# A change to a kernel

A Trainium2 kernel in raw Bass. Each change is traced through the code before it is run; then its result is given, and at the end why.

## The inputs

The reference program's inputs, by name, type and shape:

~~~text
L0_attn_x: float32 [4, 1024, 256]
L0_attn_mask: bool [512, 512]
L0_attn_Wq: float32 [256, 256]
L0_attn_Wk: float32 [256, 256]
L0_attn_Wv: float32 [256, 256]
L0_attn_Wout: float32 [256, 256]
L0_ffn_gate_w: float32 [10, 256]
L0_ffn_gate_b: float32 [10]
L0_ffn_expert_w: float32 [8, 256, 256]
L0_ffn_expert_b: float32 [8, 256]
L1_attn_Wq: float32 [256, 256]
L1_attn_Wk: float32 [16, 256]
L1_attn_Wv: float32 [16, 256]
L1_ffn_w_freq_real: float32 [256, 256]
L1_ffn_w_freq_imag: float32 [256, 256]
L1_ffn_bias: float32 [256]
~~~

## The kernel

This version passes the check below. Parts that the changes do not touch are left out, as marked.

~~~python
from contextlib import ExitStack
import numpy as np
import concourse.bass as bass
from concourse import mybir
F32 = mybir.dt.float32
BF16 = mybir.dt.bfloat16
U32 = mybir.dt.uint32
F32R = mybir.dt.float32r
ALU = mybir.AluOpType
ACT = mybir.ActivationFunctionType
AX = mybir.AxisListType
P = 128
B, S, D, H = 4, 1024, 256, 16
DH = D // H
KC = D // P
TILES = B * S // P
CHUNK = 4
CHUNKS = TILES // CHUNK
CT = CHUNK * P
HG = 4
GROUPS = B * H // HG
GF = HG * DH
HALVES = 2 * GROUPS
HQ = S // 2
KT = S // P
QT = HQ // P
PARTS = 2
Q_PARTS = (0, 0, 1)
K_PARTS = (0, 1, 0)
ROWS = len(Q_PARTS) * DH
ROW_TILE = 64
HPS = HG // 2
VW = 32
BLOCK = 32
EXPERTS, NULLS = 8, 2
GATES = EXPERTS + NULLS
# ... lines 37 to 39 left out
def ge(engine, semaphore, value):
    if isinstance(value, int) and value <= 0:
        return
    engine.wait_ge(semaphore, value)
# ... lines 44 to 49 left out
    def __init__(self, engine, semaphore):
        self.engine, self.semaphore, self.base, self.count = engine, semaphore, 0, 0
# ... lines 52 to 55 left out
def chunk_loop(engine, body, first, last=CHUNKS - 1, chain=None, per_chunk=0):
    lead, loops = 1, (CHUNKS - 4) // 2
    for c in range(first, lead):
        body(0, c)
    before = chain.count if chain else 0
    with engine.Fori(0, loops) as J:
        if chain:
            chain.base, chain.count = J * (2 * per_chunk), before
        body(J, lead)
        body(J, lead + 1)
        assert not chain or chain.count == before + 2 * per_chunk, (chain.count, before)
    if chain:
        chain.base = (loops - 1) * 2 * per_chunk
    for c in range(lead + 2 * loops, last + 1):
        body(0, c)
def on(J, u, by=0):
    return not isinstance(J, int) or 0 <= u + by < CHUNKS
class Memory:
    def __init__(self, nc, ctx):
        def sb(name, shape, dt=F32):
            return ctx.enter_context(nc.sbuf_tensor(name, shape, dt))
        self.x = sb("x_res", [P, TILES, D])
        self.z = sb("z_res", [P, GROUPS, KT, GF])
        self.v = sb("v_res", [P, GROUPS, KT, GF])
        self.mean = sb("mean_first", [P, TILES])
        self.rstd = sb("rstd_first", [P, TILES])
        self.q_stack = sb("q_stack", [P, 4, HPS, HQ], F32R)
        self.k_stack = sb("k_stack", [P, 2, HPS, S], F32R)
        self.v_group = sb("v_group", [P, 2, KT, HG, VW])
        self.scratch = sb("scratch", [P, SCRATCH])
        self.ident = sb("ident", [P, P])
        self.wout = sb("wout", [P, KC, D])
        self.wq1 = sb("wq1", [P, KC, D])
        self.wk1 = sb("wk1", [P, KC, DH])
        self.wv1 = sb("wv1", [P, KC, DH])
        self.gate_w = sb("gate_w_sb", [P, KC, GATES])
        self.gate_b = sb("gate_b_sb", [P, GATES])
        self.expert_w = sb("expert_w_sb", [P, KC, EXPERTS, D])
        self.expert_b = sb("expert_b_sb", [EXPERTS, D])
        self.index = sb("index_row", [P, EXPERTS])
        self.fold = sb("fold", [P, KC, D])
        self.eps = sb("eps_col", [P, CHUNK])
        self.minus_half = sb("minus_half", [P, CHUNK])
        self.minus_one = sb("minus_one", [P, CHUNK])
        self.per_word = sb("per_word", [P, CHUNK])
        self.zeros = sb("zeros", [P, BLOCK])
        self.minus_max = sb("minus_max", [P, 2, BLOCK])
        self.psum = ctx.enter_context(nc.psum_tensor("psum", [P, 8, 512], F32))
class Loads:
    def __init__(self, nc, ctx):
        def sem(name):
            return ctx.enter_context(nc.semaphore(name))
        self.x_first = [sem("x_loaded0"), sem("x_loaded1")]
        self.x_rest = sem("x_loaded_rest")
        self.projection, self.dft, self.rest = sem("proj_w_loaded"), sem("dft_loaded"), sem("rest_loaded")
        self.ones_set, self.ones_stored = sem("ones_set"), sem("ones_stored")
        self.n_projection = self.n_rest = 0
        self.n_dft = 16 * 5
# ... lines 114 to 117 left out
def setup(nc, m, io, loads, ones_dram):
    with ExitStack() as ctx:
        block = ctx.enter_context(nc.Block())
        @block.sync
        def _(sp):
            for c in range(2):
                load_x(sp, m, io, c, loads.x_first[c])
            sp.wait_ge(loads.ones_set, 1)
            sp.dma_start(ones_dram, m.k_stack[ROWS:ROWS + PARTS, :, :, :].bitcast(F32).rearrange(
                "s g h t -> s (g h t)")).then_inc(loads.ones_stored, 16)
        @block.scalar
        def _(act):
            act.dma_start(m.ident[:, :], io["ident"]).then_inc(loads.projection, 16)
            for dst, name in ((m.wq0, "wq0"), (m.wk0, "wk0"), (m.wv0, "wv0")):
                act.dma_start(dst[:, :, :], chunked(io[name])).then_inc(loads.projection, 16)
            loads.n_projection = 16 * 4
        @block.vector
        def _(dve):
# ... lines 136 to 141 left out
            dve.memset(m.k_stack[32:64, :, :, :].bitcast(F32), 1.0).then_inc(loads.ones_set, 1)
        @block.gpsimd
        def _(pool):
            pool.memset(m.k_stack[96:128, :, :, :].bitcast(F32), 1.0)
def load_x(sp, m, io, c, semaphore):
    x_view = io["x"].rearrange("(t p) d -> p t d", p=P)
    sp.dma_start(m.x[:, c * CHUNK:(c + 1) * CHUNK, :], x_view[:, c * CHUNK:(c + 1) * CHUNK, :]).then_inc(semaphore, 16)
def load_later_weights(sp, m, io, loads):
    rest = [(m.gate_b[:, :], io["gate_b"]),
            (m.index[:, :], io["index"]), (m.expert_b[:, :], io["expert_b"])]
    for dst, name in ((m.wout, "wout"), (m.wq1, "wq1"), (m.wk1, "wk1"), (m.wv1, "wv1"), (m.gate_w, "gate_w")):
        rest.append((dst[:, :, :], chunked(io[name])))
    experts = io["expert_w"].rearrange("e (c p) n -> p c e n", p=P)
    rest += [(m.expert_w[:, c, :, :], experts[:, c, :, :]) for c in range(KC)]
    for dst, src in rest:
        sp.dma_start(dst, src).then_inc(loads.rest, 16)
        loads.n_rest += 16
def load_filter(sp, m, io, loads):
    for dst, name in zip(dft_views(m), ("dft_cos", "dft_sin", "dft_minus_cos", "w_real", "w_imag")):
        sp.dma_start(dst, chunked(io[name])).then_inc(loads.dft, 16)
class Stacks:
    EARLY_HALVES = 2
    def __init__(self, nc, ctx, m, layer, q_dram, k_dram):
        self.m, self.shared, self.q_dram, self.k_dram = m, layer == 1, q_dram, k_dram
        self.q_loaded = [ctx.enter_context(nc.semaphore(f"q_loaded{i}_{layer}")) for i in range(4)]
        self.k_loaded = [ctx.enter_context(nc.semaphore(f"k_loaded{i}_{layer}")) for i in range(2)]
        self.ones_loaded = ctx.enter_context(nc.semaphore(f"ones_loaded_{layer}"))
        self.stored = [ctx.enter_context(nc.semaphore(f"{name}_stored_{layer}")) for name in "qk"]
# ... lines 170 to 172 left out
    def load_q(self, sp, J, r):
        slot, qh = r % 4, r % 2
        src = self.of_group(self.q_dram, 2 * J + r // 2)[:, :, :, :, qh * HQ:(qh + 1) * HQ]
        for side in range(2):
            for j, part in enumerate(Q_PARTS):
                at = side * ROW_TILE + j * DH
                sp.dma_start(self.m.q_stack[at:at + DH, slot, :, :].bitcast(F32),
                             src[:, part, side, :, :]).then_inc(self.q_loaded[slot], 16)
    def load_k(self, sp, J, r):
        slot = r % 2
        if self.shared:
            b = (2 * J + r) // (GROUPS // B)
            src = self.k_dram[bass.ds(b, 1), :, :, :].rearrange("o s (h d) t -> d (o s) h t", h=1)
        else:
            src = self.of_group(self.k_dram, 2 * J + r)
        for side in range(2):
            for j, part in enumerate(K_PARTS):
                if self.shared:
                    one = src[:, part, :, :].to_broadcast([DH, HPS, S])
                else:
# ... lines 193 to 209 stand in the diff
    xt_full, xt_ready = sem("xt_full"), sem("xt_ready")
    v_full, v_copied = sem("v_full"), sem("v_copied")
    full = [sem("q_full"), sem("k_full")]
    high = [sem("q_high"), sem("k_high")]
    low = [sem("q_low"), sem("k_low")]
    stored = stacks.stored
# ... lines 216 to 218 left out
    W = CHUNK * D
# ... lines 220 to 222 left out
    parts = [cut((2 + i * PARTS) * W, W * PARTS).bitcast(F32R).rearrange(
# ... lines 224 to 226 left out
    var = ctx.enter_context(nc.sbuf_tensor(f"var_{layer}", [P, CHUNK], F32))
    rstd = ctx.enter_context(nc.sbuf_tensor(f"rstd_{layer}", [P, 2, CHUNK], F32))
    dve_chain, pool_chain = Chain(nc.vector, dve_steps), Chain(nc.gpsimd, pool_steps)
    EARLY = 2 if shared else 0
# ... lines 231 to 236 left out
    def sync(sp):
        def body(J, u):
            if not on(J, u):
                return
            c, _, b, qh = at(J, u)
            for i, dram in enumerate((stacks.q_dram, stacks.k_dram)):
                sp.wait_ge(low[i], c + 1)
                dst = dram[bass.ds(b, 1), :, :, qh * CT:(qh + 1) * CT]
                if i == 1 and shared:
                    sp.dma_start(dst.rearrange("o s r t -> r (o s) t"),
                                 parts[i][0:KR, :, 0, :].bitcast(F32)).then_inc(stored[i], 16)
# ... lines 248 to 253 stand in the diff
                stacks.load_q(sp, 0, 0)
                stacks.load_k(sp, 0, 0)
            if isinstance(c, int) and c == CHUNKS - 2:
                stacks.load_q(sp, 0, 1)
        if loads:
            for c in range(2, CHUNKS):
                load_x(sp, m, io, c, loads.x_rest)
            load_later_weights(sp, m, io, loads)
        if shared:
            for side in range(2):
# ... lines 264 to 270 stand in the diff
    def gpsimd(pool, part="rest"):
        def body(J, u):
            if not on(J, u, 2):
                return
            c, nxt = 2 * J + u, u % 2
            pool.wait_ge(stats_ready, c + 3)
            pool_chain.then(pool.tensor_tensor(var[:, :], mv[:, nxt, :, 1], m.eps[:, :], ALU.add))
            pool.tensor_tensor(rstd[:, nxt, :], var[:, :], m.minus_half[:, :], ALU.pow).then_inc(rstd_ready, 1)
# ... lines 279 to 291 stand in the diff
                dve.wait_ge(rstd_ready, c + 2)
                ge(dve, xt_ready, c)
                for t in range(CHUNK):
                    ins = dve.tensor_scalar(xln[nxt][:, t, :], m.x[:, bass.ds((c + 1) * CHUNK + t, 1), :],
                                            mv[:, nxt, t, 0:1], rstd[:, nxt, t:t + 1], ALU.subtract, ALU.mult)
                ins.then_inc(xln_ready, 1)
# ... lines 298 to 303 stand in the diff
                    dve.wait_ge(sem, n)
                if loads and not isinstance(J, int):
                    dve.wait_ge(loads.x_rest, 16 * (CHUNKS - 2))
                for t in range(CHUNK):
                    ins = dve.bn_stats(bn[:, t, :], m.x[:, bass.ds((c + 2) * CHUNK + t, 1), :])
                dve_chain.then(ins, bare=True)
# ... lines 310 to 326 stand in the diff
            ge(act, stored[i], 16 * c)
            r = slice(0, rows[i])
            act.copy(parts[i][r, 0, 0:blocks[i], :], in_psum(i)).then_inc(high[i], 1)
        def body(J, u):
            c, par, b, qh = at(J, u)
            if on(J, u):
                take_high(0, c)
                take_high(1, c)
            if on(J, u, 1):
                act.wait_ge(xt_full, c + 2)
                ge(act, v_full, c)
                act.copy(xt[(u + 1) % 2], m.psum[:, XT_BANK:XT_BANK + 2, :]).then_inc(xt_ready, 1)
# ... lines 339 to 355 stand in the diff
            if on(J, u):
                pe.wait_ge(xt_ready, c + 1)
# ... lines 358 to 388 stand in the diff
            def _(pool):
                gpsimd(pool)
            @block.tensor
            def _(pe):
                tensor(pe)
            @block.scalar
            def _(act):
                scalar(act)
            @block.vector
            def _(dve):
                vector(dve)
            @block.sync
# ... lines 401 to 432 stand in the diff
        FOLD_BANK = S_BANK + 2
        def fold_step(pe, k):
            which, j, i, kc = k // 8, k // 4 % 2, k // 2 % 2, k % 2
            pairs = (((w_real, cos), (w_imag, sin)), ((w_real, sin), (w_imag, minus_cos)), ((a_t, cos), (nb_t, sin)))
            left, right = pairs[which][i]
            if k == 0:
                pe.wait_ge(loads.dft, loads.n_dft)
                pe.wait_ge(item_done, starts[HALVES - 1])
            if k == 8:
                pe.wait_ge(scaled, 1)
            if k == 16:
                pe.wait_ge(item_done, starts[HALVES - 1])
# ... lines 445 to 450 left out
        for where, count in zip(DRAIN, (1, 2, 1, 2, 2, 0, 1, 1, 1, 1, 2, 2) if loads else (0, 1, 1, 1, 1, 1, 1, 1, 1, 0, 0, 0)):
            FOLDS[where] = range(at + (0 if loads else 16), at + count + (0 if loads else 16))
            at += count
        def fold_copy(act, i):
            dst, scale = ((a_t, 1.0 / D), (nb_t, 1.0 / D), (m.fold[:, :, :], 1.0))[i]
# ... lines 456 to 462 left out
        def items(n):
            out = []
            for s in range(KT):
                second = s < KT // 2
                half = n + 1 if second else n + 2
                if 0 <= half < HALVES:
                    out += [(s, "unit", SIDE * side + QT * second + s % QT) for side in range(2)]
                if s == 2 and 0 <= n - 1 < HALVES:
# ... lines 471 to 476 stand in the diff
        starts, k = {}, 0
        for n in range(FIRST, LAST + 1):
            starts[n] = k
            k += len(items(n))
        FULL = len(items(LOOP_FROM))
        def start_of(J, r, per=PER):
# ... lines 483 to 489 stand in the diff
                if chain:
                    chain.base, chain.count = J * (per * per_period), before
                for r in range(LOOP_FROM, LOOP_FROM + per):
                    period(J, r)
                assert not chain or chain.count == before + per * per_period
            if chain:
                chain.base = (loops - 1) * per * per_period
            for n in range(LOOP_FROM + per * loops, LAST + 1):
                period(0, n)
# ... lines 499 to 502 left out
        def out_at(r):
            return [i for i, it in enumerate(items(r)) if it[1] == "out"][0]
        block = ctx.enter_context(nc.Block())
        @block.sync
        def _(sp):
            def period(J, r):
# ... lines 509 to 518 stand in the diff
                if not static or stacks.EARLY_HALVES <= n + 3 < HALVES:
                    stacks.load_q(sp, J, r + 3)
                if r % 2 == 0 and (not static or (n >= 2 and n // 2 + 1 < GROUPS)):
# ... lines 522 to 538 stand in the diff
        @block.gpsimd
        def _(pool):
            def v_copy(J, g):
                if shared:
                    b = (2 * J + g) // (GROUPS // B)
                    src = m.v[:, bass.ds(b * (GROUPS // B), 1), :, 0:DH].rearrange("p o t (h d) -> p (o t) h d", h=1)
                    src = src.to_broadcast([P, KT, HG, DH])
                else:
                    src = m.v[:, bass.ds(2 * J + g, 1), :, :].rearrange("p o t (h d) -> p (o t) h d", h=HG)
                pool.tensor_copy(m.v_group[:, g % 2, :, :, 0:DH], src).then_inc(v_ready, 1)
            def period(J, r):
                n = PER * J + r
                static = isinstance(J, int)
                if r % 2 == 0 and (not static or (n >= 2 and n // 2 + 1 < GROUPS)):
                    pool.wait_ge(pv_done, n * KT)
                    v_copy(J, r // 2 + 1)
# ... lines 555 to 566 stand in the diff
                loop(pool, period)
# ... lines 568 to 574 stand in the diff
                c, stage = FRONT_AT[n]
                if stage == 0:
                    done = GROUPS // B * 2 * (c // 2) + 2 * (GROUPS // B) - 1 + c % 2
                    pool.wait_ge(item_done, starts[done] + out_at(done) + 1)
                nxt["gpsimd"](pool, "front", c, stage)
            nxt["gpsimd"](pool, "early")
        @block.tensor
        def _(pe):
            def unit_half(J, unit, index, slot, half_r, kh):
                side, pair, t = unit // SIDE, unit // QT % HPS, unit % QT
                if kh == 0:
                    ge(pe, item_done, index - 1)
                if unit == 0 and kh == 0:
                    pe.wait_ge(q_loaded[half_r % 4], 96 * (J + half_r // 4 + 1))
                    pe.wait_ge(k_loaded[half_r // 2 % 2], 96 * (J + half_r // 4 + 1))
# ... lines 590 to 594 left out
                if kh == 1:
                    ins.then_inc(item_full, 1)
            def out_item(J, r, index, slot, half_r):
# ... lines 598 to 602 left out
                ins.then_inc(item_full, 1)
            def pv(J, r, s):
                n = PER * J + r
                pe.wait_ge(exp_done, n * (KT * HG) + HG * (s + 1))
# ... lines 607 to 614 left out
            def st(J, r, s, at):
                n = PER * J + r
                i, h = s * HG + at, HEAD_AT[at]
                if shared and r == 0 and i == 0:
                    pe.wait_ge(stacks.ones_loaded, 32)
                if i == 0:
                    pe.wait_ge(max_loaded[r % 2], MAX_LOADS * (2 * J + r // 2 + 1))
                bank, depth = st_ring(r, i)
                last = i - depth if i >= depth or depth > ST_BANKS else {0: -2, 1: -1, 2: -3}[i]
                if r == HALVES - 2 and i == KT * HG // 2:
                    pe.wait_ge(item_done, starts[HALVES - 1])
                ge(pe, exp_done, n * (KT * HG) + last + 1)
                rows = slice(h % 2 * ROW_TILE, h % 2 * ROW_TILE + ROWS + PARTS)
                pe.matmul(m.psum[:, bank, :],
                          m.k_stack[rows, r // 2 % 2, h // 2, s * P:(s + 1) * P],
                          m.q_stack[rows, r % 4, h // 2, :], start=True, stop=True).then_inc(st_full, 1)
            def fill(J, r, s, units, half_r):
                for _, _, unit, index, slot in units:
                    for kh in range(2):
                        unit_half(J, unit, index, slot, half_r, kh)
# ... lines 635 to 638 left out
            def period(J, r):
                on = 0 <= r < HALVES
                todo = ring(J, r)
                for s in range(KT):
# ... lines 643 to 647 left out
                    for side in range(2 if on else 0):
                        for kh in range(2):
                            if units:
                                _, _, unit, index, slot = units[side]
# ... lines 652 to 664 left out
                    if not shared and r == HALVES - 1 and s == 4:
                        assert starts[r] % 2 == 0
                        pe.wait_ge(item_done, starts[r] + 1)
# ... lines 668 to 672 left out
        def _(act):
            TURNS = 2
            def take_out(J, r):
                n = TURNS * J + r
                act.wait_ge(pv_done, n * KT)
                if not (isinstance(J, int) and n - 3 < 0):
                    act.wait_ge(item_done, start_of(J, r, TURNS) - 2 * FULL + out_at(LOOP_FROM) + 1
                                if not isinstance(J, int) else starts[n - 2] + out_at(n - 2) + 1)
                act.copy(zt[(r - 1) % 2], m.psum[:, PV_BANK, :]).then_inc(zt_ready, 1)
            def period(J, r):
# ... lines 683 to 689 left out
                for s in range(KT):
                    ge(act, pv_done, n * KT + s - P_SLOTS + 1)
                    for at, h in enumerate(HEAD_AT):
                        i = s * HG + at
                        act.wait_ge(st_full, n * (KT * HG) + i + 1)
# ... lines 695 to 699 left out
                        fold_copy(act, 0)
                    if shared and r == HALVES - 1 and s == 6:
                        fold_copy(act, 2)
                    if not shared and r == HALVES - 1 and s == 5:
                        nxt["scalar"](act, "turned")
                if not shared and r == HALVES - 1:
                    nxt["scalar"](act, "u")
                    nxt["scalar"](act, "weights")
                    fold_copy(act, 1)
            loop(act, period, per=TURNS)
        @block.vector
        def _(dve):
            chain = Chain(dve, dve_steps)
            def period(J, r):
                if not shared and r == HALVES:
                    nxt["vector"](dve, "early")
                for s, kind, unit, index, slot in ring(J, r):
                    banks = m.psum[:, S_BANK + 2 * slot:S_BANK + 2 * slot + 2, :]
                    dve.wait_ge(item_full, index + 1)
                    if kind == "unit":
                        par = (r + 1 if s < KT // 2 else r + 2) % 2
                        n = PER * J + r
                        dve.tensor_reduce(m.minus_max[:, par, unit:unit + 1], banks, AX.XY, ALU.max,
                                          negate=True).then_inc(item_done, 1)
# ... lines 724 to 730 stand in the diff
                        chain.then(dve.reciprocal(inverse[:, par, :], sums[:, :, DH]))
                        qh = (r - 1) % 2
                        g = 2 * J + (r - 1) // 2
                        dst = m.z[:, bass.ds(g, 1), qh * QT:(qh + 1) * QT, :].rearrange(
                            "p o t (h d) -> p (o t h) d", d=DH)
                        inv = inverse[:, par, :].rearrange("p (g o) -> p g o", o=1).to_broadcast([P, UNITS, DH])
                        dve.tensor_tensor(dst, sums[:, :, 0:DH], inv, ALU.mult).then_inc(item_done, 1)
                if shared and r == HALVES - 1:
                    dve.wait_ge(item_done, starts[r] + out_at(r) + 1)
                    nxt["vector"](dve, "early")
            loop(dve, period, chain, 1)
def mixture(nc, m, ctx):
    ZT_BANK, U_BANK, XT_BANK, GATE_BANK, E_BANK = 0, 1, 2, 3, 4
    PAIRS = TILES // 2
    SETS = EXPERTS // 2
    W = 2 * D
    NEXT_AT = {PAIRS - 2: -2, PAIRS - 1: -1}
    GATE_STEP = 16
    def sem(name):
        return ctx.enter_context(nc.semaphore(f"mix_{name}"))
# ... lines 751 to 781 left out
    def sb(name, shape):
        words = int(np.prod(shape[1:]))
# ... lines 784 to 797 left out
    index, real, kept, share = (sb(name, [P, 2, 2]) for name in ("index", "real", "kept", "share"))
# ... lines 799 to 802 left out
    dve_chain, pool_chain = Chain(nc.vector, dve_steps), Chain(nc.gpsimd, pool_steps)
# ... lines 804 to 807 left out
    def loop(engine, body, first, chain=None, per_pair=0):
        lead, loops = 2, (PAIRS - 6) // 2
        for p in range(first, lead):
            body(0, p)
        before = chain.count if chain else 0
        with engine.Fori(lead // 2, lead // 2 + loops) as J:
            if chain:
                chain.base, chain.count = (J - lead // 2) * (2 * per_pair), before
            body(J, 0)
            body(J, 1)
            assert not chain or chain.count == before + 2 * per_pair, (chain.count, before)
        if chain:
            chain.base = (loops - 1) * 2 * per_pair
        for p in range(lead + 2 * loops, PAIRS + 1):
            body(0, p)
    def on(J, r, by):
        return not isinstance(J, int) or 0 <= r + by < PAIRS
    def gpsimd(pool, part="rest", follow=None):
        def take_rstd(k, stats, ready, count):
            pool.wait_ge(stats, count)
# ... lines 828 to 832 left out
        def body(J, r):
            p = 2 * J + r
            if on(J, r, -1):
                take_rstd(1, y_stats, y_rstd, p)
            if on(J, r, 3):
                pair = p + 3
                b, qt = pair // (KT // 2), pair % (KT // 2) * 2
                ge(pool, zt_full, pair - 1)
                for t in range(2):
                    src = m.z[:, bass.ds(b * (GROUPS // B), GROUPS // B), bass.ds(qt + t, 1), :]
                    ins = pool.tensor_copy(zs[(r + 3) % 2][:, t, :].rearrange("p (g n) -> p g n", g=GROUPS // B),
                                           src.rearrange("p g o n -> p g (o n)"))
                ins.then_inc(zs_ready, 1)
            if on(J, r, 2):
                take_rstd(0, u_stats, u_rstd, p + 3)
            if on(J, r, 2):
                x_pair = m.x[:, bass.ds(2 * p + 4, 2), :]
                ge_bare(pool, u_normal, p + 3)
                pool.tensor_tensor(x_pair, x_pair, un, ALU.add).then_inc(u_added, 1)
                take_rstd(2, x1_stats, x1_rstd, p + 3)
            if on(J, r, -1):
                pool.wait_ge(y_normal, p)
                last = m.x[:, bass.ds(2 * (p - 1), 2), :]
                pool.tensor_tensor(last, last, yn, ALU.add).then_inc(y_added, 1)
            if isinstance(J, int) and p in NEXT_AT:
                follow["gpsimd"](pool, NEXT_AT[p])
# ... lines 859 to 863 left out
    def tensor(pe, part="rest"):
# ... lines 865 to 947 left out
    def scalar(act, part="rest"):
# ... lines 949 to 1018 left out
    def vector(dve, part="rest", follow=None):
# ... lines 1020 to 1022 left out
        def statistics(k, src, done):
            dve.bn_stats(bn[k][:, 0, :], src(0))
            step(dve.bn_stats(bn[k][:, 1, :], src(1)), bare=True)
            dve.bn_aggr(mv[k][:, 0, :], bn[k][:, 0, :])
            dve.bn_aggr(mv[k][:, 1, :], bn[k][:, 1, :]).then_inc(done, 1)
# ... lines 1028 to 1136 left out
def spectral(nc, m, ctx, io, out):
    XT_BANK, Y_BANK = 0, 4
    FRONTS = CHUNKS - 2
    LOW_ROW = 32
    G = GROUPS // B
    def sem(name):
        return ctx.enter_context(nc.semaphore(f"spec_{name}"))
# ... lines 1144 to 1147 left out
    res_ready, stored = sem("res_ready"), sem("stored")
    bias_cleared, bias_loaded = sem("bias_cleared"), sem("bias_loaded")
    dve_steps, pool_steps = sem("dve_steps"), sem("pool_steps")
    W = CHUNK * D
# ... lines 1152 to 1179 left out
    dve_chain, pool_chain = Chain(nc.vector, dve_steps), Chain(nc.gpsimd, pool_steps)
# ... lines 1181 to 1184 left out
    def gpsimd(pool, part="rest", c=None, stage=None):
# ... lines 1186 to 1283 left out
    def scalar(act):
        def copy_xt(c):
            act.wait_ge(xt_full, c + 1)
            ge(act, y_full, c - 1)
            act.copy(xt[c % 2], m.psum[:, XT_BANK + 2 * (c % 2):XT_BANK + 2 * (c % 2) + 2, :]).then_inc(xt_ready, 1)
# ... lines 1289 to 1302 left out
    def vector(dve, part="rest"):
        def statistics(k, par, src, done):
            for t in range(CHUNK):
                ins = dve.bn_stats(bn[k][:, par, t, :], src(t))
            dve_chain.then(ins)
            for t in range(CHUNK):
                ins = dve.bn_aggr(mv[k][:, par, t, :], bn[k][:, par, t, :])
            ins.then_inc(done, 1)
# ... lines 1311 to 1326 left out
        def y_part(c):
            dve.wait_ge(y_full, c + 1)
            bank = Y_BANK + 2 * (c % 2)
            statistics(2, c % 2, lambda t: m.psum[:, bank + t // 2, (t % 2) * D:(t % 2 + 1) * D], y_stats)
        def add(c):
            dve.wait_ge(y_normal, c + 1)
            dve.tensor_tensor(x_chunk(c), x_chunk(c), yn[c % 2], ALU.add).then_inc(res_ready, 1)
# ... lines 1334 to 1347 left out
    def sync(sp, part="rest"):
        if part == "bias":
            sp.wait_ge(bias_cleared, 1)
            for row in (0, LOW_ROW):
                sp.dma_start(bias[row:row + 1, :], io["bias"]).then_inc(bias_loaded, 16)
            return
        out_view = out.rearrange("(c t p) d -> c p t d", p=P, t=CHUNK)
        for c in range(CHUNKS):
            sp.wait_ge(res_ready, c + 1)
            sp.dma_start(out_view[c], x_chunk(c)).then_inc(stored, 16)
        sp.wait_ge(stored, 16 * CHUNKS)
    def run():
        with nc.Block() as block:
            @block.gpsimd
            def _(pool):
                gpsimd(pool)
            @block.tensor
            def _(pe):
                tensor(pe)
            @block.scalar
            def _(act):
                scalar(act)
            @block.vector
            def _(dve):
                vector(dve)
            @block.sync
            def _(sp):
                sync(sp)
    return {"gpsimd": gpsimd, "vector": vector, "sync": sync, "run": run}
def build(nc, io, out):
    q_dram = [nc.dram_tensor(f"q_parts{i}", [B, PARTS, D, S], F32).ap() for i in range(2)]
    k_dram = [nc.dram_tensor("k_parts0", [B, PARTS, D, S], F32).ap(),
              nc.dram_tensor("k_parts1", [B, PARTS, DH, S], F32).ap()]
    ones_dram = nc.dram_tensor("ones_rows", [PARTS, 2 * HPS * S], F32).ap()
    max_dram = nc.dram_tensor("max_parts", [2, PARTS, P, BLOCK], F32).ap()
    with ExitStack() as ctx:
# ... lines 1384 to 1402 stand in the diff
    angle = 2.0 * np.pi * (np.outer(n, n) % D) / D
    return {
        "dft_cos": np.cos(angle).astype(np.float32),
        "dft_sin": np.sin(angle).astype(np.float32),
        "dft_minus_cos": (-np.cos(angle)).astype(np.float32),
        "ident": np.eye(P, dtype=np.float32),
        "index": np.broadcast_to(np.arange(EXPERTS, dtype=np.float32), (P, EXPERTS)).copy(),
    }
def kernel(L0_attn_x, L0_attn_mask, L0_attn_Wq, L0_attn_Wk, L0_attn_Wv, L0_attn_Wout, L0_ffn_gate_w, L0_ffn_gate_b,
# ... lines 1412 to 1426 left out
    feed, io = {}, {}
    for name, a in arrays.items():
        a = np.ascontiguousarray(a)
        feed[f"in_{name}"] = a
        io[name] = nc.dram_tensor(f"in_{name}", a.shape, mybir.dt.from_np(a.dtype), kind="ExternalInput").ap()
# ... lines 1432 to 1435 left out
~~~

## The check

Each version is built for the chip and then run in the instruction-level simulator with its race detector on. The run must end, and the outputs must be finite and agree with the reference within bounds. A version can fail by a data race, a semaphore race, a deadlock, NaN or inf, wrong values, a read of memory that it has not written, or a refusal by the build. The simulator fills memory that was never written with NaN and refuses most reads of bytes that still belong to an earlier tile.

## Change 1, to the kernel above

~~~diff
--- before.py
+++ after.py
@@ -193,17 +193,60 @@
                     one = src[:, part, side, :, :]
                 at = side * ROW_TILE + j * DH
                 sp.dma_start(self.m.k_stack[at:at + DH, slot, :, :].bitcast(F32), one).then_inc(self.k_loaded[slot], 16)
+class Maxima:
+    UNITS = HG * QT
+    SIDE = UNITS // 2
+    LOADS = 16 * 2 * PARTS
+    def __init__(self, nc, ctx, m, layer, max_dram):
+        def sem(name):
+            return ctx.enter_context(nc.semaphore(f"{name}_{layer}"))
+        self.m, self.dram = m, max_dram
+        self.item_full, self.item_done = sem("item_full"), sem("item_done")
+        self.loaded = [sem(f"max_loaded{i}") for i in range(2)]
+        self.turned, self.high, self.split, self.stored = (
+            sem("max_turned"), sem("max_high"), sem("max_split"), sem("max_stored"))
+        self.words = ctx.enter_context(nc.sbuf_tensor(f"turned_{layer}", [P, 2, BLOCK], F32))
+        self.parts = ctx.enter_context(nc.sbuf_tensor(f"max_parts_{layer}", [P, 2, PARTS, BLOCK], F32R))
+    def split_parts(self, pool, par, count):
+        pool.wait_ge(self.turned, count)
+        new = self.words[:, par, :]
+        high, low = (self.parts[:, par, i, :] for i in range(PARTS))
+        pool.tensor_tensor(high, new, self.m.zeros[:, :], ALU.add).then_inc(self.high, 1)
+        pool.wait_ge(self.high, count)
+        pool.tensor_tensor(low, new, high.bitcast(F32), ALU.subtract).then_inc(self.split, 1)
+    def through_dram(self, sp, par, slot, count):
+        sp.wait_ge(self.split, count)
+        sp.dma_start(self.dram[par, :, :, :].rearrange("s k c -> k s c"),
+                     self.parts[:, par, :, :].bitcast(F32)).then_inc(self.stored, 16)
+        sp.wait_ge(self.stored, 16 * count)
+        for side in (1, 0):
+            for part in range(PARTS):
+                row = side * ROW_TILE + ROWS + part
+                dst = self.m.q_stack[row:row + 1, slot, :, :].bitcast(F32)
+                src = self.dram[par, part, :, :].rearrange("(b u) c -> u b c", u=BLOCK)
+                sp.dma_start(dst.rearrange("o h (t b c) -> o (h t) b c", t=QT, c=BLOCK),
+                             src[side * self.SIDE:(side + 1) * self.SIDE, :, :]).then_inc(self.loaded[par], 16)
 def dft_views(m):
     flat = m.v[:, :, :, :].rearrange("p g t n -> p (g t n)")
     W = KC * D
     return [flat[:, i * W:(i + 1) * W].rearrange("p (c n) -> p c n", c=KC) for i in (10, 11, 12, 13, 14, 15, 13)]
-def projection(nc, m, ctx, layer, stacks, io, loads=None, ones_dram=None):
+def projection(nc, m, ctx, layer, stacks, maxima, io, loads=None, ones_dram=None):
     shared = layer == 1
     wq, wk, wv = (m.wq1, m.wk1, m.wv1) if shared else (m.wq0, m.wk0, m.wv0)
     KB = 1 if shared else KC
     KR = DH if shared else P
     VN = DH if shared else D
-    XT_BANK, Q_BANK, K_BANK, V_BANK = 0, 2, 4, 6
+    XT_BANK, Q_BANK, K_BANK, V_BANK = (2, 4, 6, 7) if shared else (0, 2, 4, 6)
+    FILL_FROM, FILL_PER = 4, 6
+    def fill_unit(i):
+        half, k = i // maxima.UNITS, i % maxima.UNITS
+        return half, maxima.SIDE * (k % 2) + k // 2
+    def loop(engine, body, first, chain=None, per_chunk=0):
+        if not shared:
+            chunk_loop(engine, body, first, chain=chain, per_chunk=per_chunk)
+            return
+        for c in range(first, CHUNKS):
+            body(0, c)
     def sem(name):
         return ctx.enter_context(nc.semaphore(f"{name}_{layer}"))
     stats_ready, rstd_ready, xln_ready = sem("stats_ready"), sem("rstd_ready"), sem("xln_ready")
@@ -248,6 +291,20 @@
                 else:
                     sp.dma_start(dst.rearrange("o s (c r) t -> r (o s c) t", r=P),
                                  parts[i][:, :, :, :].rearrange("p s c t -> p (s c) t").bitcast(F32)).then_inc(stored[i], 16)
+            if shared:
+                if c == 2:
+                    for i in range(2):
+                        sp.wait_ge(stored[i], 16 * 2)
+                    stacks.load_q(sp, 0, 0)
+                    stacks.load_k(sp, 0, 0)
+                if c == 3:
+                    stacks.load_q(sp, 0, 1)
+                if c == 5:
+                    stacks.load_q(sp, 0, 2)
+                    stacks.load_k(sp, 0, 1)
+                if c == CHUNKS - 2:
+                    maxima.through_dram(sp, 0, 0, 1)
+                return
             if isinstance(c, int) and c == CHUNKS - 3:
                 for i in range(2):
                     sp.wait_ge(stored[i], 16 * (CHUNKS - 2))
@@ -264,7 +321,7 @@
                 row = side * ROW_TILE + ROWS
                 sp.dma_start(m.k_stack[row:row + PARTS, :, :, :].bitcast(F32).rearrange("s g h t -> s (g h t)"),
                              ones_dram).then_inc(stacks.ones_loaded, 16)
-        chunk_loop(sp, body, 0)
+        loop(sp, body, 0)
         if loads:
             sp.wait_ge(loads.rest, loads.n_rest)
             sp.wait_ge(loads.ones_stored, 16)
@@ -279,13 +336,15 @@
         if part != "rest":
             body(0, part)
             return
-        chunk_loop(pool, body, EARLY - 2, chain=pool_chain, per_chunk=1)
+        loop(pool, body, EARLY - 2, chain=pool_chain, per_chunk=1)
+        if shared:
+            maxima.split_parts(pool, 0, 1)
         if loads:
             pool.memset(m.v_group[:, :, :, :, :], 0.0).then_inc(presets, 1)
             pool.wait_ge(presets, 1)
             pool.memset(m.v_group[:, :, :, :, DH:DH + 1], 1.0).then_inc(presets, 1)
     def vector(dve, part="rest"):
-        def body(J, u):
+        def normal(J, u):
             c = 2 * J + u
             if on(J, u, 1):
                 nxt = (u + 1) % 2
@@ -298,6 +357,8 @@
                 if not shared:
                     dve.tensor_copy(m.mean[:, bass.ds((c + 1) * CHUNK, CHUNK)], mv[:, nxt, :, 0])
                     dve.tensor_copy(m.rstd[:, bass.ds((c + 1) * CHUNK, CHUNK)], rstd[:, nxt, :])
+        def statistics(J, u):
+            c = 2 * J + u
             if on(J, u, 2):
                 if loads and isinstance(J, int):
                     sem, n = (loads.x_first[c + 2], 16) if c + 2 < 2 else (loads.x_rest, 16 * (CHUNKS - 2))
@@ -310,17 +371,42 @@
                 for t in range(CHUNK):
                     ins = dve.bn_aggr(mv[:, u % 2, t, :], bn[:, t, :])
                 ins.then_inc(stats_ready, 1)
-            if not on(J, u):
-                return
-            for i in range(2):
+        def take_low(J, u, i):
+            c = 2 * J + u
+            if on(J, u):
                 r = slice(0, rows[i])
                 dve.wait_ge(high[i], c + 1)
                 dve.tensor_tensor(parts[i][r, 1, 0:blocks[i], :], in_psum(i),
                                   parts[i][r, 0, 0:blocks[i], :].bitcast(F32), ALU.subtract).then_inc(low[i], 1)
+        def reduce(c, *places):
+            if not shared or c < FILL_FROM:
+                return
+            for place in places:
+                index = FILL_PER * (c - FILL_FROM) + place
+                half, unit = fill_unit(index)
+                dve.wait_ge(maxima.item_full, index + 1)
+                dve.tensor_reduce(m.minus_max[:, half, unit:unit + 1], m.psum[:, 0:2, :], AX.XY, ALU.max,
+                                  negate=True).then_inc(maxima.item_done, 1)
+                if index == maxima.UNITS - 1:
+                    dve.wait_ge(maxima.item_done, index + 1)
+                    dve.transpose(maxima.words[:, 0, :], m.minus_max[:, 0, :]).then_inc(maxima.turned, 1)
+        def body(J, u):
+            c = 2 * J + u
+            normal(J, u)
+            if not shared:
+                statistics(J, u)
+            reduce(c, 0, 1)
+            take_low(J, u, 0)
+            reduce(c, 2)
+            take_low(J, u, 1)
+            reduce(c, 3)
+            if shared:
+                statistics(J, u)
+            reduce(c, 4, 5)
         if part != "rest":
             body(0, part)
             return
-        chunk_loop(dve, body, EARLY - 2, chain=dve_chain, per_chunk=1)
+        loop(dve, body, EARLY - 2, chain=dve_chain, per_chunk=1)
     def scalar(act):
         def take_high(i, c):
             act.wait_ge(full[i], c + 1)
@@ -339,17 +425,33 @@
             if not on(J, u):
                 return
             act.wait_ge(v_full, c + 1)
+            if shared:
+                v_new = m.psum[:, V_BANK, 0:CHUNK * VN].rearrange("p (t n) -> p t n", n=VN)
+                dst = m.v[:, bass.ds(b * (GROUPS // B), 1), qh * CHUNK:(qh + 1) * CHUNK, 0:DH]
+                act.copy(dst.rearrange("p o t n -> p (o t) n"), v_new).then_inc(v_copied, 1)
+                return
             v_new = m.psum[:, V_BANK:V_BANK + 2, :].rearrange("p b (t n) -> p (b t) n", n=D)
-            if shared:
-                dst = m.v[:, bass.ds(b * (GROUPS // B), 1), qh * CHUNK:(qh + 1) * CHUNK, 0:DH]
-                act.copy(dst.rearrange("p o t n -> p (o t) n"), v_new[:, :, 0:DH]).then_inc(v_copied, 1)
-                return
             for hg in range(GROUPS // B):
                 dst = m.v[:, bass.ds(b * (GROUPS // B) + hg, 1), qh * CHUNK:(qh + 1) * CHUNK, :]
                 ins = act.copy(dst.rearrange("p o t n -> p (o t) n"), v_new[:, :, hg * GF:(hg + 1) * GF])
             ins.then_inc(v_copied, 1)
-        chunk_loop(act, body, -1)
+        loop(act, body, -1)
     def tensor(pe):
+        def fill(c, place):
+            if not shared or c < FILL_FROM:
+                return
+            index = FILL_PER * (c - FILL_FROM) + place
+            half, unit = fill_unit(index)
+            side, pair, t = unit // maxima.SIDE, unit // QT % HPS, unit % QT
+            ge(pe, maxima.item_done, index)
+            if unit == 0:
+                pe.wait_ge(stacks.q_loaded[half], 96)
+                pe.wait_ge(stacks.k_loaded[0], 96)
+            rows_of = slice(side * ROW_TILE, side * ROW_TILE + ROWS)
+            for kh in range(2):
+                ins = pe.matmul(m.psum[:, kh, :], m.q_stack[rows_of, half, pair, t * P:(t + 1) * P],
+                                m.k_stack[rows_of, 0, pair, kh * 512:(kh + 1) * 512], start=True, stop=True)
+            ins.then_inc(maxima.item_full, 1)
         def body(J, u):
             c, par, _, _ = at(J, u)
             nxt = (u + 1) % 2
@@ -358,31 +460,41 @@
                 for i, w in enumerate((wq, wk)):
                     ge(pe, low[i], c)
                     for blk in range(blocks[i]):
+                        if blk:
+                            fill(c, 0)
                         for k in range(KC):
                             ins = pe.matmul(m.psum[0:rows[i], banks[i] + blk, :],
                                             w[:, k, blk * P:blk * P + rows[i]], xt[par][:, k, :],
                                             start=(k == 0), stop=(k == KC - 1))
                     ins.then_inc(full[i], 1)
+                    fill(c, 1 + i)
             if on(J, u, 1):
                 pe.wait_ge(xln_ready, c + 2)
                 ge(pe, xt_ready, c + 1)
                 for t in range(CHUNK):
+                    if t == CHUNK // 2:
+                        fill(c, 3)
                     for k in range(KC):
                         ins = pe.transpose(m.psum[:, XT_BANK + k, t * P:(t + 1) * P],
                                            xln[nxt][:, t, k * P:(k + 1) * P], m.ident[:, :])
                 ins.then_inc(xt_full, 1)
             if not on(J, u):
                 return
+            if shared and c == CHUNKS - 1:
+                fill(c, 3)
+            fill(c, 4)
             ge(pe, v_copied, c)
             for t in range(CHUNK):
                 for k in range(KC):
-                    ins = pe.matmul(m.psum[:, V_BANK + t // 2, (t % 2) * D:(t % 2) * D + VN],
+                    bank, at_word = (V_BANK, t * VN) if shared else (V_BANK + t // 2, (t % 2) * D)
+                    ins = pe.matmul(m.psum[:, bank, at_word:at_word + VN],
                                     xt[par][:, k, t * P:(t + 1) * P], wv[:, k, :],
                                     start=(k == 0), stop=(k == KC - 1))
             ins.then_inc(v_full, 1)
+            fill(c, 5)
         if loads:
             pe.wait_ge(loads.projection, loads.n_projection)
-        chunk_loop(pe, body, -1)
+        loop(pe, body, -1)
     def run():
         with nc.Block() as block:
             @block.gpsimd
@@ -401,32 +513,26 @@
             def _(sp):
                 sync(sp)
     return {"gpsimd": gpsimd, "vector": vector, "run": run}
-def attention(nc, m, layer, stacks, nxt, max_dram, loads=None, io=None):
+def attention(nc, m, layer, stacks, nxt, maxima, loads=None, io=None):
     shared = layer == 1
     S_BANK, ST_BANK, ST_BANKS, PV_BANK = 0, 4, 3, 7
     P_SLOTS = 4
-    UNITS = HG * QT
-    SIDE = UNITS // 2
-    MAX_LOADS = 16 * 2 * PARTS
+    UNITS, SIDE, MAX_LOADS = Maxima.UNITS, Maxima.SIDE, Maxima.LOADS
     HEAD_AT = (1, 3, 0, 2)
     with ExitStack() as ctx:
         def sem(name):
             return ctx.enter_context(nc.semaphore(f"{name}_{layer}"))
         q_loaded, k_loaded = stacks.q_loaded, stacks.k_loaded
         v_ready = sem("v_ready")
-        item_full, item_done = sem("item_full"), sem("item_done")
-        max_loaded = [sem(f"max_loaded{i}") for i in range(2)]
+        item_full, item_done = maxima.item_full, maxima.item_done
+        max_loaded, max_turned, max_split = maxima.loaded, maxima.turned, maxima.split
         st_full, exp_done, pv_done = sem("st_full"), sem("exp_done"), sem("pv_done")
         zt_ready = sem("zt_ready")
         dve_steps = sem("dve_steps_att")
-        max_turned, max_high, max_split = sem("max_turned"), sem("max_high"), sem("max_split")
-        max_stored = sem("max_stored")
         probs = [m.scratch[:, i * HG * HQ:(i + 1) * HG * HQ].rearrange("p (h q) -> p h q", h=HG)
                  for i in range(P_SLOTS)]
         off = P_SLOTS * HG * HQ
         zt = [m.scratch[:, off + i * HQ:off + (i + 1) * HQ] for i in range(2)]
-        turned = ctx.enter_context(nc.sbuf_tensor(f"turned_{layer}", [P, 2, BLOCK], F32))
-        max_parts = ctx.enter_context(nc.sbuf_tensor(f"max_parts_{layer}", [P, 2, PARTS, BLOCK], F32R))
         inverse = ctx.enter_context(nc.sbuf_tensor(f"inverse_{layer}", [P, 2, UNITS], F32))
         transforms, scaled, folded = sem("transforms"), sem("scaled"), sem("folded")
         cos, sin, minus_cos, w_real, w_imag, a_t, nb_t = dft_views(m)
@@ -471,6 +577,7 @@
                     out.append((s, "out", None))
             return out
         FIRST, LAST = -2, HALVES
+        BEGIN = 0 if shared else FIRST
         FRONT_AT = {first + i: (c, i) for c, first in enumerate((8, 11, 16, 19, 24, 27)) for i in range(3)}
         LOOP_FROM, PER = 1, 4
         LOOPS = (HALVES - 2 - LOOP_FROM) // PER
@@ -483,7 +590,7 @@
             return starts[r] if isinstance(J, int) else J * (per * FULL) + starts[r]
         def loop(engine, period, chain=None, per_period=0, per=PER):
             loops = LOOPS * PER // per
-            for n in range(FIRST, LOOP_FROM):
+            for n in range(BEGIN, LOOP_FROM):
                 period(0, n)
             before = chain.count if chain else 0
             with engine.Fori(0, loops) as J:
@@ -509,10 +616,11 @@
                 n = PER * J + r
                 static = isinstance(J, int)
                 ge(sp, st_full, n * KT * HG)
-                if r == FIRST:
-                    stacks.load_k(sp, 0, 1)
+                if r == BEGIN:
                     if shared:
                         nxt["sync"](sp, "bias")
+                    else:
+                        stacks.load_k(sp, 0, 1)
                 if loads and r == HALVES - 3:
                     sp.wait_ge(v_ready, GROUPS)
                     load_filter(sp, m, io, loads)
@@ -522,17 +630,7 @@
                     stacks.load_k(sp, J, r // 2 + 1)
                 if not static or 0 <= n + 1 < HALVES:
                     par = (r + 1) % 2
-                    sp.wait_ge(max_split, n + 2)
-                    sp.dma_start(max_dram[par, :, :, :].rearrange("s k c -> k s c"),
-                                 max_parts[:, par, :, :].bitcast(F32)).then_inc(max_stored, 16)
-                    sp.wait_ge(max_stored, 16 * (n + 2))
-                    for side in (1, 0):
-                        for part in range(PARTS):
-                            row = side * ROW_TILE + ROWS + part
-                            dst = m.q_stack[row:row + 1, (r + 1) % 4, :, :].bitcast(F32)
-                            src = max_dram[par, part, :, :].rearrange("(b u) c -> u b c", u=BLOCK)
-                            sp.dma_start(dst.rearrange("o h (t b c) -> o (h t) b c", t=QT, c=BLOCK),
-                                         src[side * SIDE:(side + 1) * SIDE, :, :]).then_inc(max_loaded[par], 16)
+                    maxima.through_dram(sp, par, (r + 1) % 4, n + 2)
             for i in range(2):
                 sp.wait_ge(stacks.stored[i], 16 * CHUNKS)
             loop(sp, period)
@@ -555,12 +653,7 @@
                 if not static or 0 <= n + 1 < HALVES:
                     par = (r + 1) % 2
                     ge(pool, max_loaded[par], MAX_LOADS * (2 * J + (r + 1) // 2))
-                    pool.wait_ge(max_turned, n + 2)
-                    new = turned[:, par, :]
-                    high, low = (max_parts[:, par, i, :] for i in range(PARTS))
-                    pool.tensor_tensor(high, new, m.zeros[:, :], ALU.add).then_inc(max_high, 1)
-                    pool.wait_ge(max_high, n + 2)
-                    pool.tensor_tensor(low, new, high.bitcast(F32), ALU.subtract).then_inc(max_split, 1)
+                    maxima.split_parts(pool, par, n + 2)
             v_copy(0, 0)
             v_copy(0, 1)
             if not shared:
@@ -568,7 +661,7 @@
                 nxt["gpsimd"](pool, "early")
                 return
             nxt["gpsimd"](pool, "bias")
-            for n in range(FIRST, LAST + 1):
+            for n in range(BEGIN, LAST + 1):
                 period(0, n)
                 if n not in FRONT_AT:
                     continue
@@ -724,7 +817,7 @@
                         if unit == UNITS - 1:
                             dve.wait_ge(item_done, index + 1)
                             ge(dve, max_split, n)
-                            dve.transpose(turned[:, par, :], m.minus_max[:, par, :]).then_inc(max_turned, 1)
+                            dve.transpose(maxima.words[:, par, :], m.minus_max[:, par, :]).then_inc(max_turned, 1)
                     else:
                         sums = banks[:, 0, :].rearrange("p (g w) -> p g w", w=VW)
                         par = (r - 1) % 2
@@ -1384,19 +1477,20 @@
         m = Memory(nc, ctx)
         loads = Loads(nc, ctx)
         stacks = [Stacks(nc, ctx, m, layer, q_dram[layer], k_dram[layer]) for layer in range(2)]
+        maxima = [Maxima(nc, ctx, m, layer, max_dram) for layer in range(2)]
         with ExitStack() as phase_ctx:
             first_weights(nc, m, phase_ctx)
             setup(nc, m, io, loads, ones_dram)
-            projection(nc, m, phase_ctx, 0, stacks[0], io, loads)["run"]()
+            projection(nc, m, phase_ctx, 0, stacks[0], maxima[0], io, loads)["run"]()
         with ExitStack() as phase_ctx:
             experts = mixture(nc, m, phase_ctx)
-            attention(nc, m, 0, stacks[0], experts, max_dram, loads, io)
-            second = projection(nc, m, phase_ctx, 1, stacks[1], io, ones_dram=ones_dram)
+            attention(nc, m, 0, stacks[0], experts, maxima[0], loads, io)
+            second = projection(nc, m, phase_ctx, 1, stacks[1], maxima[1], io, ones_dram=ones_dram)
             experts["run"](second)
             second["run"]()
         with ExitStack() as phase_ctx:
             last = spectral(nc, m, phase_ctx, io, out)
-            attention(nc, m, 1, stacks[1], last, max_dram)
+            attention(nc, m, 1, stacks[1], last, maxima[1])
             last["run"]()
 def constants():
     n = np.arange(D)
~~~

### Trace

1. Hunks in order.
   - New `Maxima` class: 8 semaphores, `words` [P,2,32] and `parts` [P,2,2,32] per layer, plus `split_parts` and `through_dram`.
   - `projection`, layer 1: banks become XT 2-3, Q 4-5, K 6, V 7, with 0-1 for fills. New `fill_unit`, and a `loop` that is static for layer 1.
   - `sync`: loads move to c = 2, 3, 5, and `through_dram` goes at c = 6.
   - Pool: `split_parts` after its loop.
   - Vector: body split into `normal`, `statistics`, `take_low` and `reduce`; statistics come after both `take_low` calls in layer 1.
   - Scalar: V read from bank 7, 64 words.
   - Tensor: `fill` at places 0 to 5 per chunk; V output at `t * VN`.
   - `attention`: semaphores and buffers come from `maxima`; `BEGIN = 0` in layer 1; `load_k(0, 1)` only in layer 0.
   - `build`: creates two `Maxima`.

2. Does the item count agree? Fills run for c = 4..7, six each, so indices 0..23. In the old schedule, `items(-2)` gives 8 units (half 0, units 0-3 and 8-11). `items(-1)` gives 8 units for half 0 and 8 for half 1. Neither has an "out" item, since n - 1 is negative. `starts` still counts from FIRST, so `starts[0]` = 24. That equals the 24 increments on `item_full` and `item_done`.

3. Are they the same units? `fill_unit(0..15)` gives half 0 units 0,8,1,9,...,7,15. Indices 16..23 give half 1 units 0,8,1,9,2,10,3,11. Period 0 then begins with half 1 units 4,12 (`QT * second + s % QT`). The columns of `minus_max[:, 1]` are completed there. Index 15 is unit 15, so the transpose follows all sixteen, after `wait_ge(item_done, 16)`. Columns 16..31 belong to an initialisation in left-out lines that the old transpose also read. Closed.

4. PSUM banks, layer 1. Q has two blocks and K has `KB = 1`, so K needs only bank 6. `banks` and `in_psum` are left out; their uses take `banks[i] + blk`. V writes 4 x 16 words in bank 7, each k pair started and stopped before the next t. A later start clears bits, not finished data, which the Trainium skill's PSUM page states. ACT reads exactly words 0:64 of bank 7 as [P,4,16] into a [P,4,16] destination. PE rewrites that bank only after `ge(pe, v_copied, c)`. Banks 0-1 are written after `ge(pe, item_done, index)` and read after `item_full >= index + 1`, so PE and DVE never meet there. The mixture's last use of banks 0-1 belongs to its own `run`, called before the second projection's.

5. Are the fill operands loaded? Fill 0 (c = 4) waits `q_loaded[0] >= 96` and `k_loaded[0] >= 96`. `load_q` issues 2 sides x 3 parts x 16 = 96, and `load_k` the same. Index 16 (c = 6, place 4) waits `q_loaded[1] >= 96`, issued at c = 3. Rows are 0:48 and 64:112, legal row starts, with 128 stationary columns and 512 moving, one bank per matmul. The rows 48-49 and 112-113 that `through_dram` writes in slot 0 are outside the fill's rows. Closed.

6. Are the DRAM sources complete at c = 2? Batch 0 is chunks 0 and 1. SP has just issued chunk 2's store, then waits `stored[i] >= 32` with 48 promised. Could chunk 2's partial increments meet that wait in place of chunk 1's? Chunk 2's store follows `sp.wait_ge(low[i], 3)`. `low` 3 follows `high` 3, which ACT raises after `ge(act, stored[i], 16 * c)` with c = 2, that is 32. The count was fully 32 before chunk 2's store was issued, so only chunks 0 and 1 can have met it. Both i are covered, and chunk 2 goes to batch 1, another region.

7. Later loads. c = 3 loads q half 1 into slot 1; c = 5 loads half 2 (group 1, still batch 0) into slot 2 and k group 1 into slot 1. Attention at n = 0 has `EARLY_HALVES <= 3`, so it loads half 3. Half 2, formerly loaded at n = -1, is the one moved, and so is `load_k(0, 1)`. Nothing is loaded twice or missed, so the 96 multiples stay exact.

8. Deadlock, middle trip c = 5.
   - PE: Q block 0, fill 0, Q block 1, fill 1, K, fill 2, half the transposes, fill 3, the rest, fill 4, V, fill 5.
   - DVE: normal, reduce 0, 1, low 0, reduce 2, low 1, reduce 3, statistics, reduce 4, 5.
   - Q and K wait `low >= c`, from the previous DVE trip. Fill 1 needs reduce 0 only.
   - Low 0 needs Q and ACT, and PE is past Q by fill 1.
   - Fill 3 needs `xln_ready` c + 2, from normal at the head of this trip, and `xt_ready` c + 1, from ACT's previous trip.
   - V needs `v_copied` c, from ACT's previous trip.
   - Both sides take items in the same order, with no cycle.

9. Moving statistics after low: pool's rstd for chunk c + 2 is needed by normal(c + 1), the next DVE trip, so it is still produced first. `mv` slot u % 2 is rewritten after normal(c - 1) read it and after pool's earlier read, known through `rstd_ready`. The early parts -2 and -1 give stats 0, then normal 0 and stats 1; `loop` starts at 0. The chain stays static with base 0 and its count continues.

10. Last trips. At c = 6, DVE reduces index 15 at place 3. The transpose raises `turned` to 1, and pool, whose last body is c = 5, splits. SP at c = 6 has already issued chunk 6's stores before `through_dram` waits for `split`. ACT's `stored >= 112` for chunk 7 is therefore reachable. At c = 7 transposes are off, and place 3 is supplied by the explicit `fill(c, 3)`. Indices 18..23 all occur.

11. Counters into attention. `turned`, `split` and `stored` (max) are 1, 1 and 16; period 0 asks for n + 2 = 2, 2 and 32. PE period 0 asks `max_loaded[0] >= 64`, and `through_dram` gives 2 x 2 x 16 = 64. Before half 2 reuses `parts[:, 0]` and `max_dram[0]`, pool waits `max_loaded[0] >= 64` (n = 1). DVE before rewriting `words[:, 0]` waits `max_split >= 1`. The DVE attention chain has no "out" item at n <= 0, so its count is unchanged. The bodies of some PE and ACT periods are left out; what they did at n < 0 is not visible.

12. Space and names: each layer's `Maxima` takes 256 + 512 B, so 768 B is added during attention and 1536 B in the other phases. SCRATCH and several buffers are left out, so no total can be formed. Sixteen semaphores are held in total, small against the 256 on the core, of which some are reserved. Names carry the layer suffix; `max_parts_0` and `max_parts_1` differ from the DRAM `max_parts`.

13. Weighing: no fault is met. The riskiest new access is the batch-0 load at c = 2, behind a wait for 32 while 48 is on its way. It is closed by `ge(act, stored[i], 16 * c)` feeding `high`, `low` and then chunk 2's store. What remains is left-out attention lines and the unformed SBUF total. The forecast is that the version passes.

Verdict before the run: it passes the check (chance of passing: 84 in 100).

### Result

The version failed with a data race.

~~~text
RaceCondition: Single-core race (core 0)
WRITE(scratch) without proper synchronization with prior op READ(scratch) that updates q_stored_1 to 128, but this WRITE only waited on q_stored_1 >= 112. The prior op is SDMA packets on HWDGE queue of SP (qSPDynamicHW) engines 0,1,2,3,4,5,6,7,8,9,10,11,12,13,14,15 (#539 on engine 0).
Prior Instruction I-7348 :  SP DMACopy wait:S[q_low_1]>=8 out=[dt.float32@q_parts1_set+1573376:[[1024, 128], [131072, 4], [1, 512]]] in=[dt.float32@scratch_set+2048:[[9216, 128], [512, 4], [1, 512]]] queue=qSPDynamicHW mode=Copy oob_is_err=True cce_op=AluOpType.bypass single_packet=False ant_dge_precooked=True  update:S[q_stored_1]+=16
Current Instruction I-10105 : ACT Activation wait:S[st_full_1]>=5 out=[dt.float32@scratch_set+2560:[[9216, 128], [1, 512]]] in=[dt.float32@psum_set+2560:[[4096, 128], [1, 512]], 0, 0.25, 0] func=ActivationFunctionType.Exp  update:S[exp_done_1]++1
~~~

## Trying a fix

The message shows ACT's exp (`st_full_1` >= 5) writing scratch word 2560 while SP's last Q store (`q_low_1` >= 8) still reads words 2048 to 4095. In `projection`, ACT last waits at c = 7, for 16 * 7 = 112; that store raises `q_stored_1` to 128. Formerly layer 1's first max loads followed SP's wait for `16 * CHUNKS` in `attention`, so `max_loaded`, `st` and exp came after the stores. The line `maxima.through_dram(sp, 0, 0, 1)` at `CHUNKS - 2` moved those loads ahead of chunk 7's stores. The K store from `parts[1]`, words 4096 onward, has the same gap. A repair can order the attention's scratch writes after both final stores. ACT writes `probs` and `zt`, so a wait before its loop covers both and keeps the early maxima.

~~~diff
--- before.py
+++ after.py
@@ -800,4 +800,6 @@
                     nxt["scalar"](act, "weights")
                     fold_copy(act, 1)
+            for i in range(2):
+                act.wait_ge(stacks.stored[i], 16 * CHUNKS)
             loop(act, period, per=TURNS)
         @block.vector
~~~

Both stores of all eight chunks must reach 128 before ACT writes any `probs` or `zt`, which closes the Q race and its K twin. The stores were issued in the projection and depend on nothing in attention, so the wait cannot deadlock; in layer 0 it repeats SP's own condition. No space or count changes. The remaining risk is another order that the old late max loads supplied, perhaps in left-out lines, which this race hid. Chance of passing: 86 in 100.

The patched version passed the check.

The run confirms the order: with ACT waiting for both final stores, the race is gone and no other fault shows; the patched version was not run on a chip. It cures the fault and keeps the early maxima. It gives up the overlap of the first exps, even those in `probs[0]`, with the last stores; in layer 0 it repeats an order already held. The K overlap rests on the left-out `cut`, and no run tested that half alone.

## Why change 1 failed

The rule is in the Trainium skill's DMA page: only the full increment shows that a transfer's data has landed, so an engine that overwrites a buffer which a DMA reads must be ordered after that DMA, for example by a wait for its full count, made by the engine itself or handed on to it. ACT's wait in `take_high` covers the previous chunk's stores, never the last one's. Before the change, the last pair was covered by SP's wait for `16 * CHUNKS`, handed on through the maxima. A chip could store exp values as chunk 7's Q parts, depending on timing.

The trace in hindsight. Step 11 went wrong. It recounted "PE period 0 asks `max_loaded[0] >= 64`, and `through_dram` gives 2 x 2 x 16 = 64" and stopped at the value, as if a count that still matches still carried the same order. Step 10 even placed `through_dram` at c = 6, and no step asked what chunk 7's stores read or who overwrites it.

The printed code gives most of the answer: `parts` is cut at `(2 + i * PARTS) * W`, `probs` is `m.scratch[:, i * HG * HQ:(i + 1) * HG * HQ]`, and attention's wait for `16 * CHUNKS` sits on SP alone. That `cut` takes from scratch is in left-out lines; the message shows it. Following the first exps back through `st_full` and `max_loaded[0]` to the c = 6 transfer meets no wait for chunk 7's stores.

Step 13 therefore named the wrong access as riskiest, though its argument about the c = 2 load holds. The counts in steps 2, 5 and 7 stand on recount.

To carry over. When a transfer moves to an earlier phase and its semaphore also gated the next phase, list every wait that stood before it on the issuing queue, and check that each buffer reused by the next phase still has an ordered path from the last DMA that reads or writes it.
